# A change to a kernel

A Trainium2 kernel in raw Bass. Each change is traced through the code before it is run; then its result is given, and at the end why.

## The inputs

From the reference program:

~~~python
kernel_name = 'mk_sandwich_d1_jaxref_r8_5bbef2'
~~~

The reference program's inputs, by name, type and shape:

~~~text
L0_attn_hidden_states: float32 [1, 1024, 512]
L0_attn_in_proj_w: float32 [18560, 512]
L0_attn_conv_w: float32 [10240, 1, 4]
L0_attn_conv_b: float32 [10240]
L0_attn_dt_bias: float32 [128]
L0_attn_A_log: float32 [128]
L0_attn_D: float32 [128]
L0_attn_norm_weight: float32 [8192]
L0_attn_out_proj_w: float32 [512, 8192]
L0_ffn_W_gate: float32 [1376, 512]
L0_ffn_W_up: float32 [1376, 512]
L0_ffn_W_down: float32 [512, 1376]
~~~

## The kernel

This version passes the check below. Parts that the changes do not touch are left out, as marked.

~~~python
from contextlib import ExitStack
import concourse.bass as bass
from concourse import mybir
F32 = mybir.dt.float32
F32R = mybir.dt.float32r
BF16 = mybir.dt.bfloat16
ALU = mybir.AluOpType
ACT = mybir.ActivationFunctionType
P = 128
L = 1024
NC = L // P
HID = 512
# ... lines 13 to 15 left out
G = 8
TAPS = 4
UP = 4
# ... lines 19 to 21 left out
BANK = 512
EPS = 1e-5
DFF = 1376
FT = -(-DFF // P)
KR = 24
KS = KR + 12
def wait(eng, sem, value):
    if isinstance(value, int) and value <= 0:
        return
    eng.wait_ge(sem, value)
# ... lines 32 to 36 left out
        last = pe.matmul(out, w_lo[:, w], x_hi[:, kc, cols], start=False, stop=(kc == KC - 1))
# ... lines 38 to 42 left out
def build(nc, x, w_bcdt, w_main, w_ffn, w_down, bc_par, conv_par, norm_w, dt_bias, a_log,
          ident_c, tri_c, after_c, ones_c, rows_c, out):
    ctx = ExitStack()
    with ctx:
# ... lines 47 to 51 left out
        psum = ctx.enter_context(nc.psum_tensor("psum", [P, 8 * BANK], F32))
        def banks(b, n=1):
            return psum[:, b * BANK:(b + n) * BANK]
        xT_hi = sb("xT_hi", [P, KC, L], F32R)
        xT_lo = sb("xT_lo", [P, KC, L], F32R)
        acc = sb("acc", [P, NC, HID], F32)
# ... lines 58 to 83 left out
        f_bn, f_st, f_var, f_rstd, f_n1, f_add, f_xn = (
            sem("f_" + n) for n in ("bn", "st", "var", "rstd", "n1", "add", "xn"))
# ... lines 86 to 90 left out
def row_stats(dve, src, stats, mv, tiles, s_bn, s_st, count):
    for t in tiles:
        last = dve.bn_stats(stats[:, t, :], src(t))
    last.then_inc(s_bn, 1)
    dve.wait_ge(s_bn, count)
    for t in tiles:
        last = dve.bn_aggr(mv[:, t, :], stats[:, t, :])
    last.then_inc(s_st, 1)
def row_deviation(act, mv, rstd, eps_t, tiles, s_st, s_var, count):
    ts = slice(tiles[0], tiles[-1] + 1)
    act.wait_ge(s_st, count)
    act.activation(rstd[:, ts], mv[:, ts, 1], ACT.Sqrt, bias=eps_t[:, :]).then_inc(s_var, 1)
def normalise(dve, dst, src, mv, rstd, tiles, s_var, s_rstd, count, s_done):
    ts = slice(tiles[0], tiles[-1] + 1)
# ... lines 105 to 107 left out
    for t in tiles:
        dve.tensor_scalar(dst(t), src(t), mv[:, t, 0:1], rstd[:, t:t + 1], ALU.subtract, ALU.mult)\
# ... lines 110 to 117 left out
        last = pe.transpose(banks(4 + t % 4)[:, kc * P:(kc + 1) * P], src[:, t, kc * P:(kc + 1) * P], ident[:, :])
    last.then_inc(s_xt, 1)
def rows_hi(act, t, xT_hi, banks, s_xt, s_xh):
    act.wait_ge(s_xt, t + 1)
    act.activation(xT_hi[:, :, t * P:(t + 1) * P], banks(4 + t % 4).rearrange("p (k t) -> p k t", k=KC),
                   ACT.Copy).then_inc(s_xh, 1)
def rows_lo(dve, t, xT_hi, xT_lo, banks, s_xh, s_xl):
    dve.wait_ge(s_xh, t + 1)
    dve.tensor_tensor(xT_lo[:, :, t * P:(t + 1) * P], banks(4 + t % 4).rearrange("p (k t) -> p k t", k=KC),
                      xT_hi[:, :, t * P:(t + 1) * P].bitcast(F32), ALU.subtract).then_inc(s_xl, 1)
class Between:
    def __init__(self, a):
        self.acc, self.rows, self.mv, self.rstd, self.stats, self.eps_t = (
            a[n] for n in ("acc", "rows_sb", "mv", "rstd", "stats", "eps_t"))
        self.xT_hi, self.xT_lo, self.banks, self.ident = (a[n] for n in ("xT_hi", "xT_lo", "banks", "ident"))
        self.x, self.bn, self.st, self.var, self.rs, self.n1, self.added, self.xn = (
            a["f_" + n] for n in ("x", "bn", "st", "var", "rstd", "n1", "add", "xn"))
        self.xt, self.xh, self.xl = a["f_xt"], a["f_xh"], a["f_xl"]
    @staticmethod
    def count(norm, p):
        return 4 * (p // 2) + 2 * norm + p % 2 + 1
    def block_tile(self, t):
        return self.acc[:, t, :]
    def rows_tile(self, t):
        return self.rows[:, t, :]
    def vector_norm0(self, dve, half):
        pairs = (2 * half, 2 * half + 1)
        for p in pairs:
            row_stats(dve, self.block_tile, self.stats, self.mv, pair(p), self.bn, self.st, self.count(0, p))
        for p in pairs:
            normalise(dve, self.block_tile, self.block_tile, self.mv, self.rstd, pair(p), self.var, self.rs,
                      self.count(0, p), self.n1)
    def vector_norm1(self, dve, half):
        pairs = (2 * half, 2 * half + 1)
        for p in pairs:
            dve.wait_ge(self.added, p + 1)
            row_stats(dve, self.block_tile, self.stats, self.mv, pair(p), self.bn, self.st, self.count(1, p))
# ... lines 155 to 160 stand in the diff
        for p in (2 * half, 2 * half + 1):
            pool.wait_ge(self.x[p], 16)
            pool.wait_ge(self.n1, 2 * p + 2)
# ... lines 164 to 174 stand in the diff
        for t in range(4 * half, 4 * half + 4):
            transpose_rows(pe, t, self.rows, self.banks, self.ident, self.xn, self.xl, self.xt)
def ffn_split_hi(act, a, n, s_mm):
    act.wait_ge(a["f_raw"][n % 4], 16 * (n // 4 + 1))
    wait(act, s_mm, n - 1)
    act.activation(a["w_hi"][n % 2][:, :], a["w_raw"][n % 4][:, :], ACT.Copy).then_inc(a["f_hi"], 1)
def ffn_split_lo(dve, a, n):
    dve.wait_ge(a["f_hi"], n + 1)
    dve.tensor_tensor(a["w_lo"][n % 2][:, :], a["w_raw"][n % 4][:, :], a["w_hi"][n % 2][:, :].bitcast(F32),
                      ALU.subtract).then_inc(a["f_lo"], 1)
def prologue(nc, a):
    x, w_bcdt = a["x"], a["w_bcdt"]
    bcg_dram, acs_dram, banks, psum = a["bcg_dram"], a["acs_dram"], a["banks"], a["psum"]
    xT_hi, xT_lo, acc, ident, tri, ones = (a[n] for n in ("xT_hi", "xT_lo", "acc", "ident", "tri", "ones"))
    dts_dram, w_main = a["dts_dram"], a["w_main"]
    w_hi, w_lo, w_raw, hb, mv, rstd, eps_t, x_sb, stats = (
        a[n] for n in ("w_hi", "w_lo", "w_raw", "hb", "mv", "rstd", "eps_t", "rows_sb", "stats"))
    sums_mv, sums_st, half_st, rows_f = (a[n] for n in ("sums_mv", "sums_st", "half_st", "rows_f"))
    ctx = ExitStack()
    with ctx:
        def sb(name, shape, dt):
            return ctx.enter_context(nc.sbuf_tensor(name, shape, dt))
        def sem(name):
            return ctx.enter_context(nc.semaphore("p_" + name))
        xn = sb("pxn", [P, NC, HID], F32)
        after = sb("pafter", [P, P], F32)
        bias = sb("pbias", [P, 1], F32)
        alog_b = sb("palog", [P, HEADS], F32)
        zr = sb("pzr", [P, L], F32)
        e = sb("pe_", [P, L], F32)
        w1 = sb("pw1", [P, L], F32)
        ln = sb("pln", [P, L], F32)
        d = sb("pd", [P, L], F32)
        m0 = sb("pm0", [P, L], F32)
# ... lines 209 to 223 left out
        s_hi, s_lo, s_mm = sem("hi"), sem("lo"), sem("mm")
# ... lines 225 to 236 left out
        with nc.Block() as block:
            @block.sync
            def _(sp):
# ... lines 240 to 267 left out
                def group(g, tiles, before):
                    if tiles:
                        sp.wait_ge(s_lo, 2 * g + 3)
                        sp.dma_start(w_raw[0][:, :], w_bcdt[2 * g + 4]).then_inc(s_raw[0], 16)
                    if tiles == 2:
                        sp.wait_ge(s_lo, 2 * g + 4)
                        sp.dma_start(w_raw[1][:, :], w_bcdt[2 * g + 5]).then_inc(s_raw[1], 16)
                    if not tiles:
# ... lines 276 to 278 left out
                    if tiles:
# ... lines 280 to 286 left out
                    if tiles:
# ... lines 288 to 332 left out
            def split_hi(act, n, slot, raw_count):
                wait(act, s_raw[slot], 16 * raw_count)
                wait(act, s_mm, n - 1)
                act.activation(w_hi[slot][:, :], w_raw[slot][:, :], ACT.Copy).then_inc(s_hi, 1)
            def next_hi(act, n):
                act.wait_ge(a["hs_raw"][n], 16)
                act.wait_ge(s_mm, 2 * G + 1)
                act.activation(w_hi[n][:, :], w_raw[n][:, :], ACT.Copy).then_inc(a["hs_hi"], 1)
            def next_lo(dve, n):
                dve.wait_ge(a["hs_hi"], n + 1)
                dve.tensor_tensor(w_lo[n][:, :], w_raw[n][:, :], w_hi[n][:, :].bitcast(F32),
                                  ALU.subtract).then_inc(a["hs_lo"], 1)
            def split_lo(dve, n, slot):
                dve.wait_ge(s_hi, n + 1)
                dve.tensor_tensor(w_lo[slot][:, :], w_raw[slot][:, :], w_hi[slot][:, :].bitcast(F32),
                                  ALU.subtract).then_inc(s_lo, 1)
            @block.scalar
            def _(act):
# ... lines 351 to 361 left out
                split_hi(act, 0, 0, 1)
                high(1)
                split_hi(act, 1, 1, 1)
# ... lines 365 to 368 left out
                act.wait_ge(s_mm, 1)
# ... lines 370 to 372 left out
                split_hi(act, 2, 0, 2)
                act.wait_ge(s_soft, 2)
                act.activation(ln[:, :], w1[:, :], ACT.Ln).then_inc(s_act, 1)
                def dt_rows():
                    act.wait_ge(s_dtt, 1)
                    act.activation(dt_t[:, :, :], banks(0, 2).rearrange("p (c h) -> p c h", h=HEADS), ACT.Copy)\
                       .then_inc(s_dtv, 1)
                def decays():
# ... lines 381 to 388 left out
                    act.activation(part[0][:, :], banks(2, 2), ACT.Copy).then_inc(s_parta, 1)
                def last_tr():
                    act.wait_ge(s_tr, G)
                    act.wait_ge(s_stb, 16 * (G - 1))
                    act.activation(b_st[:, :, :], TR.rearrange("p (c n) -> p c n", n=P), ACT.Copy)\
                       .then_inc(s_tev, 1)
                def group(g, more, before, with_decays=False):
                    if before:
                        split_hi(act, 2 * g + 2, 0, g + 2)
                    for k in range(2):
                        m = 2 * g + k
                        act.wait_ge(s_mm, m + 2)
                        if k and not more:
                            next_hi(act, 0)
                        if not k and more:
                            split_hi(act, 2 * g + 3, 1, g + 2)
# ... lines 405 to 417 left out
                        if not k and before:
                            act.wait_ge(s_tr, g)
                            wait(act, s_stb, 16 * (g - 1))
                            act.activation(b_st[:, :, :], TR.rearrange("p (c n) -> p c n", n=P), ACT.Copy)\
# ... lines 422 to 436 left out
            def _(dve):
# ... lines 438 to 458 left out
                split_lo(dve, 0, 0)
                low(1)
                norm(3)
                split_lo(dve, 1, 1)
# ... lines 463 to 465 left out
                dve.wait_ge(s_mm, 1)
# ... lines 467 to 475 left out
                split_lo(dve, 2, 0)
                step(dve.tensor_scalar(d[:, :], w1[:, :], 1.0, None, ALU.subtract))
                step(dve.tensor_scalar(m0[:, :], d[:, :], 0.0, None, ALU.is_equal))
                step(dve.tensor_tensor(d[:, :], d[:, :], m0[:, :], ALU.add))
                def invert(h):
                    cols = slice(h * BANK, (h + 1) * BANK)
# ... lines 482 to 487 left out
                def cumulate():
                    a_dt()
                    dve.wait_ge(s_parta, 1)
                    dve.tensor_tensor(rest[:, :], banks(2, 2), part[0][:, :], ALU.subtract).then_inc(s_keep, 1)
                def tables():
# ... lines 493 to 497 left out
                    dve.tensor_tensor(part[2][:, :], rest[:, :], part[1][:, :], ALU.subtract).then_inc(s_keep, 1)
# ... lines 499 to 503 left out
                def group(g, more, before, chores=(None, None, None)):
                    if before:
                        split_lo(dve, 2 * g + 2, 0)
                    for k in range(2):
                        m = 2 * g + k
                        if not k and more:
                            split_lo(dve, 2 * g + 3, 1)
# ... lines 511 to 526 left out
                def mask_products(g):
                    dve.wait_ge(s_gm, g + 1)
                    wait(dve, s_stg, 16 * g)
# ... lines 530 to 547 left out
            def _(pe):
                pe.wait_ge(s_const, 16)
                def dt_half(h):
                    pe.wait_ge(s_xl, 4 * h + 4)
                    return project(pe, banks(h), w_hi[0], w_lo[0], xT_hi, xT_lo, slice(h * BANK, (h + 1) * BANK))
# ... lines 553 to 560 left out
                dt_half(1).then_inc(s_mm, 1)
# ... lines 562 to 567 left out
                def cumulate():
# ... lines 569 to 572 left out
                    for n in range(2):
                        last = pe.matmul(banks(2 + n), ones[:, :], fl[:, n * BANK:(n + 1) * BANK],
                                         start=True, stop=True)
                    last.then_inc(s_cum, 1)
                    for n in range(2):
                        last = pe.matmul(banks(n), after[:, :], fl[:, n * BANK:(n + 1) * BANK],
# ... lines 579 to 585 left out
                def proj(g, k):
                    n = 2 * g + k + 1
                    pe.wait_ge(s_lo, n + 1)
                    wait(pe, s_cv, 2 * g + k - 1)
                    for h in range(2):
                        last = project(pe, U[k][:, h * BANK:(h + 1) * BANK], w_hi[n0(k)], w_lo[n0(k)],
                                       xT_hi, xT_lo, slice(h * BANK, (h + 1) * BANK))
                    last.then_inc(s_mm, 1)
                def n0(k):
                    return 1 - k
                def transposes(g):
                    pe.wait_ge(s_silu, 2 * g + 1)
                    wait(pe, s_tev, g)
# ... lines 599 to 606 left out
                def b_c(g):
                    pe.wait_ge(s_silu, 2 * g + 2)
                    wait(pe, s_gmv, g)
# ... lines 610 to 618 left out
                def next_tile(n):
                    pe.wait_ge(a["hs_lo"], n + 1)
                    pe.wait_ge(s_cv, 2 * G - 1 + n)
                    for h in range(2):
                        last = project(pe, U[n][:, h * BANK:(h + 1) * BANK], w_hi[n], w_lo[n],
                                       xT_hi, xT_lo, slice(h * BANK, (h + 1) * BANK))
# ... lines 625 to 645 left out
def heads(nc, a):
# ... lines 647 to 649 left out
    x, hst, between = a["x"], a["rows_sb"], Between(a)
    xT_hi, xT_lo, acc, ident, ones = (a[n] for n in ("xT_hi", "xT_lo", "acc", "ident", "ones"))
    w_hi, w_lo, w_raw, hb, eps_t = (a[n] for n in ("w_hi", "w_lo", "w_raw", "hb", "eps_t"))
    ctx = ExitStack()
    with ctx:
# ... lines 655 to 671 left out
        g_hi = [sb(f"g_hi{s}", [P, BANK], F32R) for s in range(2)]
        g_lo = [sb(f"g_lo{s}", [P, BANK], F32R) for s in range(2)]
# ... lines 674 to 677 left out
        s_hi, s_lo, s_mm = a["hs_hi"], a["hs_lo"], a["hs_mm"]
# ... lines 679 to 687 left out
        s_ghi, s_glo, s_rp, s_rv, s_rq, s_rr, s_acc = (
# ... lines 689 to 696 left out
        AHEAD = 6
# ... lines 698 to 714 left out
        with nc.Block() as block:
            @block.sync
            def _(sp):
                def load_w(J, n):
                    src = n if n < 2 * UT else 2 * UT + (n - 2 * UT) % G
                    wait(sp, s_lo, JW * J + n - 3)
                    sp.dma_start(w_raw[n % 4][:, :], w_main[J, src]).then_inc(s_raw[n % 4], 16)
                def load_bcg(J, q, c):
                    wait(sp, s_yd, done8(J, q, max(c - 1, 0)))
                    sp.dma_start(bcg[c % 2][:, :, :, :], bcg_dram[c, :, UP * q:UP * q + UP, :, :])\
                      .then_inc(s_bcg[c % 2], 16)
                def unit(J, q):
                    first = UT * q
                    sp.wait_ge(a["s_pat"], 3)
                    wait(sp, s_yd, done8(J, q, 0))
# ... lines 730 to 745 left out
                def norm_group(J, loaded):
                    if not loaded:
                        for n in range(UP):
                            load_w(J, n)
                        wait(sp, s_skip, 8 * J)
                        sp.dma_start(cpar[:, :, :], a["conv_par"][J]).then_inc(s_cpar, 16)
                    wait(sp, s_yd, done8(J, 0, 0))
                    sp.dma_start(dts[:, :, :, :], dts_dram[J]).then_inc(s_dts, 16)
                    wait(sp, s_lo, JW * J)
# ... lines 755 to 765 left out
            def split_hi(act, J, n):
                s = n % 2
                act.wait_ge(s_raw[n % 4], 16 * (JW // 4) * J + 16 * (n // 4 + 1))
                wait(act, s_mm, JW * J + n - 1)
                if n < 2 * UT:
                    ins = act.activation(w_hi[s][:, :], w_raw[n % 4][:, :], ACT.Copy)
                else:
                    i = (n - 2 * UT) % G
                    ins = act.activation(w_hi[s][:, :], w_raw[n % 4][:, :], ACT.Copy, scale=nwt[:, i:i + 1])
                ins.then_inc(s_hi, 1)
            def split_lo(dve, J, n):
                s = n % 2
                dve.wait_ge(s_hi, JW * J + n + 1)
                if n < 2 * UT:
                    ins = dve.tensor_tensor(w_lo[s][:, :], w_raw[n % 4][:, :], w_hi[s][:, :].bitcast(F32),
                                            ALU.subtract)
                else:
                    i = (n - 2 * UT) % G
                    ins = dve.scalar_tensor_tensor(w_lo[s][:, :], w_raw[n % 4][:, :], nwt[:, i:i + 1],
                                                   w_hi[s][:, :].bitcast(F32), ALU.mult, ALU.subtract)
                ins.then_inc(s_lo, 1)
            @block.scalar
            def _(act):
                def evacuate(J, q, i):
                    act.wait_ge(s_tr, tile4(J, q, i) + 1)
                    if i == 0:
                        wait(act, s_xdt, done8(J, q, 0))
                        wait(act, s_xdec, done7(J, q, 0))
                    act.activation(hst[:, :, i * P:(i + 1) * P], TR.rearrange("p (c n) -> p c n", n=P), ACT.Copy)\
                       .then_inc(s_tev, 1)
                def abs_sums(J, q, c):
                    act.wait_ge(s_d, done8(J, q, c) + 1)
                    act.activation(D, D, ACT.Abs).then_inc(s_dabs, 1)
                def exp_sums(J, q, c):
                    wait(act, s_yd, done8(J, q, max(c - 1, 0)))
# ... lines 801 to 803 left out
                    if c:
                        wait(act, s_t1, done7(J, q, max(c - 2, 0)))
                        act.wait_ge(s_e, done7(J, q, c))
                        act.activation(edec[c % 2][:, :], EB, ACT.Exp).then_inc(s_eexp, 1)
                def evacuate_gate(J, q, j):
                    i = j // 2
                    if j % 2:
                        act.wait_ge(s_mm, JW * J + UT * q + UP + i + 1)
                    else:
                        act.wait_ge(s_g, tile4(J, q, i) + 1)
                        wait(act, s_sa, summed(J, 0, i) if q else 7 * J)
                        if q and i == 0:
                            act.wait_ge(s_xg, tile4(J, 0, 0) + 1)
                    act.activation(gate[:, i, (j % 2) * BANK:(j % 2 + 1) * BANK], GATE[j % 2], ACT.Copy)\
                       .then_inc(s_gev, 1)
                def gate_silu(J, q, i):
                    act.activation(gate[:, i, :], gate[:, i, :], ACT.Silu).then_inc(s_gs, 1)
                def square(J, q, i):
                    act.wait_ge(s_xg, tile4(J, q, i) + 1)
                    if q == 0 and i == 0:
                        wait(act, s_rp, J)
                        dst = sq_acc[:, :]
                    else:
                        dst = gate[:, i, :]
                    act.activation(dst, hsc[:, 4 * q + i, :], ACT.Square).then_inc(s_sq, 1)
                def unit(J, q, started):
                    first = UT * q
                    if q == 0:
                        if not started:
                            split_hi(act, J, 0)
                            split_hi(act, J, 1)
                        act.wait_ge(s_cpar, 16 * J + 16)
                    for i in range(UP):
                        m = tile4(J, q, i)
                        act.wait_ge(s_mm, JW * J + first + i + 1)
                        wait(act, s_tr, m - 1 if i >= 2 else tile4(J, q, 0))
                        wait(act, s_skip, m - 1 if i >= 2 else tile4(J, q, 0))
                        if i or not started:
                            act.activation(hb[i % 2][:, :], U[i % 2], ACT.Identity,
                                           bias=cpar[:, 4 * q + i, TAPS:TAPS + 1],
                                           scale=cpar[:, 4 * q + i, TAPS - 1:TAPS]).then_inc(s_tap, 1)
                        if i >= 2:
                            evacuate(J, q, i - 2)
                        split_hi(act, J, first + i + 2)
                        if q and i >= 2:
                            square(J, 0, i - 2)
                        if q:
                            if i == 0:
                                act.wait_ge(s_gev, done8(J, q, 0))
                                gate_silu(J, 0, 0)
# ... lines 854 to 863 stand in the diff
                    evacuate(J, q, UP - 1)
                    exp_sums(J, q, 0)
                    evacuate_gate(J, q, 1)
                    split_hi(act, J, first + UP + 2)
                    evacuate_gate(J, q, 2)
                    if q:
                        square(J, 0, UP - 2)
                        square(J, 0, UP - 1)
                    for c in range(NC):
                        if c + 1 < NC:
                            abs_sums(J, q, c + 1)
                            exp_sums(J, q, c + 1)
                        if c in FOLLOW:
                            evacuate_gate(J, q, FOLLOW[c])
                        if c in SPLIT:
                            if q and c == 4:
                                act.wait_ge(s_nwt, 16 * J + 16)
                            split_hi(act, J, first + UP + 3 + SPLIT[c])
                        if q and c in (5, 6):
                            product_hi(J, c - 5)
                def product_hi(J, k):
                    half, i = divmod(k, G)
                    wait(act, s_mm, JW * J + (2 * UT if k >= 2 else 0) + k - 1)
                    act.wait_ge(s_xg, tile4(J, 0, max(i, UP - 1)) + 1)
                    act.activation(g_hi[k % 2][:, :], hsc[:, i, half * BANK:(half + 1) * BANK], ACT.Copy)\
                       .then_inc(s_ghi, 1)
                def norm_group(J, started):
                    unit(J, 0, started)
                    unit(J, 1, False)
                    for k in range(-1, 2 * G):
                        if 2 <= k + 1 < 2 * G:
                            split_hi(act, J, 2 * UT + k + 1)
                            product_hi(J, k + 1)
                        if k == -1:
# ... lines 898 to 915 stand in the diff
                    if c == 0:
                        dve.wait_ge(s_tev, tile4(J, q, UP))
                        dve.wait_ge(s_dts, 16 * J + 16)
                    wait(dve, s_yd, done8(J, q, max(c - 1, 0)))
                    dve.tensor_tensor(pairs(xdt[c % 2][:, :]), pairs(hst[:, c, :]), by_head(0, c, q),
                                      ALU.mult).then_inc(s_xdt, 1)
                def decay_products(J, q, c):
                    dve.wait_ge(s_dexp, done8(J, q, c) + 1)
                    dve.wait_ge(s_bcg[c % 2], 16 * (8 * J + 4 * q + c // 2 + 1))
                    v = m_t[c % 2][:, :, :].rearrange("p r (i l) -> p r i l", i=UP)
                    dve.tensor_tensor(v, v, bcg[c % 2][:, :, 2, :].unsqueeze(1).to_broadcast([P, 2, UP, P]),
                                      ALU.mult).then_inc(s_m, 1)
                def gate_y(J, q, i):
                    if i == 0:
                        dve.wait_ge(s_y1, done8(J, q, NC))
                        dve.wait_ge(s_y2, done7(J, q, NC - 1))
# ... lines 932 to 944 stand in the diff
                        m = tile4(J, q, i)
                        dve.wait_ge(s_tap, m + 1)
                        for s in range(1, TAPS):
                            if started and not i:
                                break
                            dve.scalar_tensor_tensor(hb[i % 2][:, s:], U[i % 2][:, :L - s],
                                                     cpar[:, 4 * q + i, TAPS - 1 - s:TAPS - s],
                                                     hb[i % 2][:, s:], ALU.mult, ALU.add)\
                               .then_inc(s_taps[s - 1], 1)
                            if s < TAPS - 1:
                                dve.wait_ge(s_taps[s - 1], m + 1)
                        split_lo(dve, J, first + i + 2)
                        if q:
                            gate_y(J, 0, i)
                    scale_dt(J, q, 0)
                    decay_products(J, q, 0)
                    split_lo(dve, J, first + UP + 2)
                    dve.wait_ge(s_skip, tile4(J, q, UP))
                    for c in range(NC):
                        y = hsc[:, 4 * q:4 * q + UP, tok(c)]
                        if c + 1 < NC:
                            scale_dt(J, q, c + 1)
                        if c:
                            dve.wait_ge(s_yo, done7(J, q, c))
                            dve.wait_ge(s_eexp, done7(J, q, c))
                            wait(dve, s_y2, done7(J, q, c - 1))
                            dve.tensor_tensor(y_off[:, :], YO, edec[c % 2][:, :], ALU.mult).then_inc(s_t1, 1)
                        if c < NC - 1:
                            dve.wait_ge(s_s, done7(J, q, c + 1))
                            if c:
                                dve.wait_ge(s_carry, done6(J, q, c))
                                ins = dve.tensor_tensor(state[(c + 1) % 2][:, :], carried[:, :], ST, ALU.add)
                            else:
                                ins = dve.tensor_copy(state[1][:, :], ST)
# ... lines 979 to 985 left out
                            dve.wait_ge(s_y1, done8(J, q, c) + 1)
                            dve.wait_ge(s_t1, done7(J, q, c))
                            dve.tensor_tensor(y, y, y_off[:, :].rearrange("p (i l) -> p i l", i=UP), ALU.add)\
                               .then_inc(s_y2, 1)
                        if c in SPLIT:
                            split_lo(dve, J, first + UP + 3 + SPLIT[c])
                        if q and c in (5, 6):
                            product_lo(J, c - 5)
                def product_lo(J, k):
                    half, i = divmod(k, G)
                    dve.wait_ge(s_ghi, 16 * J + k + 1)
                    dve.tensor_tensor(g_lo[k % 2][:, :], hsc[:, i, half * BANK:(half + 1) * BANK],
                                      g_hi[k % 2][:, :].bitcast(F32), ALU.subtract).then_inc(s_glo, 1)
                def norm_group(J, started):
                    if not started:
                        split_lo(dve, J, 0)
                        split_lo(dve, J, 1)
                    if not started:
                        add_rows(J - 1, 1)
                    unit(J, 0, started)
                    unit(J, 1, False)
                    for k in range(-1, 2 * G):
                        if 2 <= k + 1 < 2 * G:
                            split_lo(dve, J, 2 * UT + k + 1)
                            product_lo(J, k + 1)
                        if 0 <= k + 1 < UP:
                            gate_y(J, 1, k + 1)
                        if k == AHEAD + 1:
                            dve.wait_ge(s_rp, J + 1)
                            dve.tensor_scalar(rs[:, :], banks(0)[:, 0:NC], 1.0 / (G * P), EPS,
                                              ALU.mult, ALU.add).then_inc(s_rv, 1)
                        if k == AHEAD + 4:
                            dve.wait_ge(s_rq, J + 1)
# ... lines 1019 to 1033 stand in the diff
                    if c == 0:
                        pool.wait_ge(s_tev, tile4(J, q, UP))
                        pool.wait_ge(s_dts, 16 * J + 16)
                    wait(pool, s_s, done7(J, q, max(c - 1, 0)))
                    pool.tensor_tensor(pairs(xdec[c % 2][:, :]), pairs(hst[:, c, :]), by_head(1, c, q),
                                       ALU.mult).then_inc(s_xdec, 1)
                def add_squares(J, q, i):
                    pool.wait_ge(s_sq, tile4(J, q, i) + 1)
                    wait(pool, s_sa, summed(J, q, i) - 1)
                    pool.tensor_tensor(sq_acc[:, :], sq_acc[:, :], gate[:, i, :], ALU.add).then_inc(s_sa, 1)
                def unit(J, q):
                    for i in range(UP):
                        if q and i == 3:
                            add_squares(J, 0, 1)
                        pool.wait_ge(s_silu, tile4(J, q, i) + 1)
                        if i == 0 and q == 0:
                            wait(pool, s_glo, 16 * J)
                        pool.tensor_tensor(hsc[:, 4 * q + i, :], hb[i % 2][:, :],
                                           cpar[:, 4 * q + i, TAPS + 1:TAPS + 2].to_broadcast([P, L]),
                                           ALU.mult).then_inc(s_skip, 1)
                    scale_decay(J, q, 0)
                    for c in range(NC - 1):
                        if c + 1 < NC - 1:
                            scale_decay(J, q, c + 1)
                        if q and c < 2:
                            add_squares(J, 0, c + 2)
                        if c:
                            pool.wait_ge(s_state, done7(J, q, c))
                            pool.tensor_tensor(pairs(carried[:, :]), pairs(state[c % 2][:, :]),
                                               by_head(2, c, q), ALU.mult).then_inc(s_carry, 1)
                def norm_group(J):
                    unit(J, 0)
                    unit(J, 1)
                    for i in range(UP):
# ... lines 1068 to 1077 left out
                between.gpsimd(pool, 0)
            @block.tensor
            def _(pe):
                def transposes(J, q, i):
# ... lines 1082 to 1085 left out
                    elif q == 0:
                        wait(pe, s_acc, 2 * J)
# ... lines 1088 to 1098 left out
                def sum_starts(J, q, c):
                    wait(pe, s_eexp, done7(J, q, c - 1))
                    pe.matmul(EB, half_st[:, :], sums_mv[:, :, tok(c)], start=True, stop=True).then_inc(s_e, 1)
                def hs_tile(J, q, i):
# ... lines 1103 to 1105 left out
                    elif q == 0:
                        wait(pe, s_acc, 2 * J - 1)
# ... lines 1108 to 1113 left out
                    for h in range(2):
                        last = project(pe, U[i % 2][:, h * BANK:(h + 1) * BANK], w_hi[n % 2], w_lo[n % 2],
                                       xT_hi, xT_lo, slice(h * BANK, (h + 1) * BANK))
                    last.then_inc(s_mm, 1)
                def gate_half(J, q, j):
# ... lines 1119 to 1122 left out
                    last = project(pe, GATE[s], w_hi[n % 2], w_lo[n % 2], xT_hi, xT_lo,
                                   slice(s * BANK, (s + 1) * BANK))
                    last.then_inc(s_mm if s else s_g, 1)
                def unit(J, q, started):
                    for i in range(UP):
# ... lines 1128 to 1131 left out
                        if i == 2:
                            pe.wait_ge(s_sums, 16 * 7 * (2 * J + q + 1))
                            wait(pe, s_dexp, done8(J, q, 0))
                            if q == 0:
                                wait(pe, s_acc, 2 * J)
# ... lines 1137 to 1143 left out
                    for c in range(NC):
                        b, s = bcg[c % 2], c % 2
                        pe.wait_ge(s_bcg[s], 16 * (8 * J + 4 * q + c // 2 + 1))
                        if c:
                            pe.wait_ge(s_state, done7(J, q, c))
                            wait(pe, s_t1, done7(J, q, c - 1))
# ... lines 1150 to 1177 left out
                def norm_group(J, started):
# ... lines 1179 to 1182 left out
                    for k in range(2 * G):
                        half, i = divmod(k, G)
# ... lines 1185 to 1187 left out
                        pe.wait_ge(s_glo, 16 * J + k + 1)
                        pe.wait_ge(s_lo, JW * J + 2 * UT + k + 1)
                        for t in range(4):
                            if k == 0 and t == 3:
                                pe.wait_ge(s_y1, done8(J, 1, NC))
                            last = out_rows(pe, banks(4 - 4 * half + t), g_hi[k % 2], g_lo[k % 2],
                                            w_hi[k % 2], w_lo[k % 2], tok(t), i == 0, i == G - 1)
                        last.then_inc(s_mm, 1)
                        if k == AHEAD:
# ... lines 1197 to 1206 left out
                pe.wait_ge(s_acc, 2 * G - 1)
                between.tensor(pe, 0)
def ffn(nc, a):
    w_ffn, w_down, out, banks = a["w_ffn"], a["w_down"], a["out"], a["banks"]
    xT_hi, xT_lo, acc, rows_sb = (a[n] for n in ("xT_hi", "xT_lo", "acc", "rows_sb"))
    w_hi, w_lo, w_raw, hb, mv, rstd, eps_t, stats = (
        a[n] for n in ("w_hi", "w_lo", "w_raw", "hb", "mv", "rstd", "eps_t", "stats"))
    between = Between(a)
    s_raw, s_lo, s_xl = a["f_raw"], a["f_lo"], a["f_xl"]
    ctx = ExitStack()
    with ctx:
        def sb(name, shape, dt):
            return ctx.enter_context(nc.sbuf_tensor(name, shape, dt))
        def sem(name):
            return ctx.enter_context(nc.semaphore("f_" + name))
        h_ff = sb("h_ff", [P, FT, L], F32)
        g_hi = [sb(f"fg_hi{s}", [P, BANK], F32R) for s in range(2)]
        g_lo = [sb(f"fg_lo{s}", [P, BANK], F32R) for s in range(2)]
        s_mm, s_silu, s_h, s_ghi, s_glo = (sem(n) for n in ("mm", "silu", "h", "ghi", "glo"))
        s_fin, s_obn, s_ost, s_ovar, s_orstd, s_on, s_sum, s_out = (
            sem(n) for n in ("fin", "obn", "ost", "ovar", "orstd", "on", "sum", "out"))
        NT = 2 * FT
        NW = NT + 2 * FT
        LAST = [[0, 1, 2, 3], [4], [5], [6], [7]]
        with nc.Block() as block:
            @block.sync
            def _(sp):
                for n in range(4, NW):
                    sp.wait_ge(s_lo, n - 3)
                    src = w_ffn[n] if n < NT else w_down[(n - NT) % FT]
                    sp.dma_start(w_raw[n % 4][:, :], src).then_inc(s_raw[n % 4], 16)
                for t in range(NC):
                    sp.wait_ge(s_sum, t + 1)
                    sp.dma_start(out[t * P:(t + 1) * P, :], rows_sb[:, t, :]).then_inc(s_out, 16)
                sp.wait_ge(s_out, 16 * NC)
            @block.gpsimd
            def _(pool):
                between.gpsimd(pool, 1)
            @block.scalar
            def _(act):
                def split_hi(n):
                    if n < NW:
# ... lines 1249 to 1269 stand in the diff
                    deviation(j)
            @block.vector
            def _(dve):
                def split_lo(n):
                    if n < NW:
                        ffn_split_lo(dve, a, n)
                def row_bank(t):
                    return banks(4 - 4 * (t // 4) + t % 4)
                def rows_tile(t):
                    return rows_sb[:, t, :]
                def last_stats(j):
                    if 1 <= j <= 3:
                        dve.wait_ge(s_fin, j)
                    else:
                        dve.wait_ge(s_mm, NT + (FT if j == 0 else 2 * FT))
                    row_stats(dve, row_bank, stats, mv, LAST[j], s_obn, s_ost, j + 1)
                def last_norm(j):
                    normalise(dve, rows_tile, row_bank, mv, rstd, LAST[j], s_ovar, s_orstd, j + 1, s_on)
                    for t in LAST[j]:
                        dve.wait_ge(s_on, t + 1)
                        dve.tensor_tensor(rows_sb[:, t, :], rows_sb[:, t, :], acc[:, t, :], ALU.add)\
# ... lines 1291 to 1310 stand in the diff
                        last_norm(0)
                last_stats(1)
                for j in range(2, 5):
                    last_stats(j)
                    last_norm(j - 1)
                last_norm(4)
            @block.tensor
            def _(pe):
                def tile_half(n, h):
                    return project(pe, banks(4 * (n // 2 % 2) + 2 * (n % 2) + h), w_hi[n % 2], w_lo[n % 2],
                                   xT_hi, xT_lo, slice(h * BANK, (h + 1) * BANK))
                pe.wait_ge(s_lo, 2)
                for k in range(2):
                    tile_half(k, 0)
                between.tensor(pe, 1)
                pe.wait_ge(s_xl, NC)
                for k in range(2):
                    tile_half(k, 1).then_inc(s_mm, 1)
                for n in range(2, NT):
                    pe.wait_ge(s_lo, n + 1)
# ... lines 1331 to 1339 stand in the diff
                        last = out_rows(pe, banks(4 - 4 * half + t), g_hi[k % 2], g_lo[k % 2], w_hi[k % 2],
                                        w_lo[k % 2], slice(t * P, (t + 1) * P), f == 0, f == FT - 1)
                        if k == 2 * FT - 1 and t < 3:
                            last.then_inc(s_fin, 1)
                    last.then_inc(s_mm, 1)
def kernel(**inputs):
    import numpy as np
    import concourse.bacc as bacc
    from concourse.bass_utils import run_bass_kernel_spmd
    a = {k.split("_", 1)[1]: np.asarray(v) for k, v in inputs.items()}
    inter, hid = HEADS * HD, HID
    wi = a["attn_in_proj_w"]
    def pairs_first(v):
        v = v.reshape((G, 2, 2, UP, HD) + v.shape[1:])
        v = v.transpose((0, 2, 3, 1, 4) + tuple(range(5, v.ndim)))
        return v.reshape((G, 2, UP, P) + v.shape[5:])
    def tiles(w):
        n = w.shape[0]
        return np.ascontiguousarray(w.reshape(n, P, KC, P).transpose(0, 3, 2, 1).reshape(n, P, KC * P))
    gate, hs, bc, dt = np.split(wi, [inter, 2 * inter, 2 * inter + 2 * G * P])
    bc = bc.reshape(2, G, P, hid).transpose(1, 0, 2, 3).reshape(2 * G, P, hid)
    w_bcdt = tiles(np.concatenate([dt[None], bc]))
    hs_t = tiles(pairs_first(hs).reshape(-1, P, hid)).reshape(G, 2, UP, P, KC * P)
    gate_t = tiles(pairs_first(gate).reshape(-1, P, hid)).reshape(G, 2, UP, P, KC * P)
    wo = pairs_first(np.ascontiguousarray(a["attn_out_proj_w"].T)).reshape(G, 1, 2 * UP, P, hid)
    w_main = np.concatenate([np.concatenate([hs_t, gate_t], 2).reshape(G, 2 * UT, P, hid), wo[:, 0]], 1)
    def channels(v):
        b = v[inter:].reshape(2, G, P, -1).swapaxes(0, 1).reshape(2 * G, P, -1)
        return b, pairs_first(v[:inter]).reshape(G, 2 * UP, P, -1).swapaxes(1, 2)
    bc_par, hs_par = channels(np.concatenate([a["attn_conv_w"].reshape(-1, TAPS), a["attn_conv_b"][:, None]], 1))
    d_par = pairs_first(np.repeat(a["attn_D"], HD)).reshape(G, 2 * UP, P, 1).swapaxes(1, 2)
    pad = FT * P - DFF
    wg = np.pad(a["ffn_W_gate"], ((0, pad), (0, 0))).reshape(FT, P, hid)
    wu = np.pad(a["ffn_W_up"], ((0, pad), (0, 0))).reshape(FT, P, hid)
    w_ffn = tiles(np.stack([wg, wu], 1).reshape(2 * FT, P, hid))
    w_down = np.ascontiguousarray(np.pad(a["ffn_W_down"].T, ((0, pad), (0, 0))).reshape(FT, P, hid))
# ... lines 1376 to 1403 left out
~~~

## The check

Each version is built for the chip and then run in the instruction-level simulator with its race detector on. The run must end, and the outputs must be finite and agree with the reference within bounds. A version can fail by a data race, a semaphore race, a deadlock, NaN or inf, wrong values, a read of memory that it has not written, or a refusal by the build. The simulator fills memory that was never written with NaN and refuses most reads of bytes that still belong to an earlier tile.

## Change 1, to the kernel above

~~~diff
--- before.py
+++ after.py
@@ -155,6 +155,7 @@
         for p in pairs:
             normalise(dve, self.rows_tile, self.block_tile, self.mv, self.rstd, pair(p), self.var, self.rs,
                       self.count(1, p), self.xn)
+    def vector_low(self, dve, half):
         for t in range(4 * half, 4 * half + 4):
             rows_lo(dve, t, self.xT_hi, self.xT_lo, self.banks, self.xh, self.xl)
     def gpsimd(self, pool, half):
@@ -164,11 +165,12 @@
             for t in pair(p):
                 last = pool.tensor_tensor(self.acc[:, t, :], self.acc[:, t, :], self.rows[:, t, :], ALU.add)
             last.then_inc(self.added, 1)
-    def scalar(self, act, half):
+    def scalar_deviations(self, act, half):
         for norm in range(2):
             for p in (2 * half, 2 * half + 1):
                 row_deviation(act, self.mv, self.rstd, self.eps_t, pair(p), self.st, self.var,
                               self.count(norm, p))
+    def scalar_high(self, act, half):
         for t in range(4 * half, 4 * half + 4):
             rows_hi(act, t, self.xT_hi, self.banks, self.xt, self.xh)
     def tensor(self, pe, half):
@@ -854,10 +856,9 @@
                             if i + 1 < UP:
                                 gate_silu(J, 0, i + 1)
                         if i == UP - 1:
+                            abs_sums(J, q, 0)
                             evacuate_gate(J, q, 0)
                             evacuate(J, q, i - 1)
-                        if i == UP - 1:
-                            abs_sums(J, q, 0)
                         act.wait_ge(s_cv, m + 1)
                         act.activation(hb[i % 2][:, :], hb[i % 2][:, :], ACT.Silu).then_inc(s_silu, 1)
                     act.activation(warm[:, :], eps_t[:, :], ACT.Exp)
@@ -898,18 +899,19 @@
                             act.wait_ge(s_gev, done8(J, 1, NC))
                         if 0 <= k + 1 < UP:
                             gate_silu(J, 1, k + 1)
-                        if 0 <= k < UP:
-                            square(J, 1, k)
+                        if 0 <= k - 1 < UP:
+                            square(J, 1, k - 1)
                         if k == AHEAD + 2:
                             act.wait_ge(s_rv, J + 1)
                             act.activation(rs[:, :], rs[:, :], ACT.Sqrt).then_inc(s_rq, 1)
                 norm_group(0, True)
                 with act.Fori(1, G) as J:
                     norm_group(J, False)
-                between.scalar(act, 0)
+                between.scalar_deviations(act, 0)
                 for n in range(2):
                     act.wait_ge(s_mm, JW * G - 1 + n)
                     ffn_split_hi(act, a, n, None)
+                between.scalar_high(act, 0)
             @block.vector
             def _(dve):
                 def scale_dt(J, q, c):
@@ -932,13 +934,14 @@
                     dve.wait_ge(s_gs, tile4(J, q, i) + 1)
                     y = hsc[:, 4 * q + i, :]
                     dve.tensor_tensor(y, y, gate[:, i, :], ALU.mult).then_inc(s_xg, 1)
-                def add_rows(J, half):
+                def add_rows(J, half, tiles=range(4)):
                     dve.wait_ge(s_mm, JW * J + 2 * UT + G * (half + 1))
-                    for t in range(4):
+                    for t in tiles:
                         row = 4 * half + t
                         last = dve.scalar_tensor_tensor(acc[:, row, :], banks(4 - 4 * half + t), rs[:, row:row + 1],
                                                         acc[:, row, :], ALU.mult, ALU.add)
-                    last.then_inc(s_acc, 1)
+                    if 3 in tiles:
+                        last.then_inc(s_acc, 1)
                 def unit(J, q, started):
                     first = UT * q
                     for i in range(UP):
@@ -1019,15 +1022,17 @@
                             dve.reciprocal(rs[:, :], rs[:, :]).then_inc(s_rr, 1)
                         if k == AHEAD + 5:
                             dve.wait_ge(s_rr, J + 1)
-                            add_rows(J, 0)
+                        if AHEAD + 5 <= k <= AHEAD + 8:
+                            add_rows(J, 0, [k - AHEAD - 5])
                 norm_group(0, True)
                 with dve.Fori(1, G) as J:
                     norm_group(J, False)
                 between.vector_norm0(dve, 0)
+                between.vector_norm1(dve, 0)
                 add_rows(G - 1, 1)
-                between.vector_norm1(dve, 0)
                 for n in range(2):
                     ffn_split_lo(dve, a, n)
+                between.vector_low(dve, 0)
             @block.gpsimd
             def _(pool):
                 def scale_decay(J, q, c):
@@ -1249,21 +1254,26 @@
                         ffn_split_hi(act, a, n, s_mm)
                 def deviation(j):
                     row_deviation(act, mv, rstd, eps_t, LAST[j], s_ost, s_ovar, j + 1)
-                between.scalar(act, 1)
+                between.scalar_deviations(act, 1)
+                between.scalar_high(act, 1)
+                def product_hi(k):
+                    half, f = divmod(k, FT)
+                    wait(act, s_mm, NT + k - 1 if k >= 2 else 0)
+                    act.wait_ge(s_h, f + 1)
+                    act.activation(g_hi[k % 2][:, :], h_ff[:, f, half * BANK:(half + 1) * BANK], ACT.Copy)\
+                       .then_inc(s_ghi, 1)
                 for f in range(FT):
+                    if f == FT - 1:
+                        product_hi(0)
+                        product_hi(1)
                     act.wait_ge(s_mm, 2 * f + 1)
                     split_hi(2 * f + 2)
                     wait(act, s_h, f - 1)
                     act.activation(hb[f % 2][:, :], banks(4 * (f % 2), 2), ACT.Silu).then_inc(s_silu, 1)
                     split_hi(2 * f + 3)
-                for k in range(2 * FT):
-                    half, f = divmod(k, FT)
-                    if k >= 2:
-                        split_hi(NT + k)
-                    wait(act, s_mm, NT + k - 1 if k >= 2 else 0)
-                    act.wait_ge(s_h, f + 1)
-                    act.activation(g_hi[k % 2][:, :], h_ff[:, f, half * BANK:(half + 1) * BANK], ACT.Copy)\
-                       .then_inc(s_ghi, 1)
+                for k in range(2, 2 * FT):
+                    split_hi(NT + k)
+                    product_hi(k)
                     if k == FT + 3:
                         deviation(0)
                 for j in range(1, 5):
@@ -1291,20 +1301,25 @@
                            .then_inc(s_sum, 1)
                 between.vector_norm0(dve, 1)
                 between.vector_norm1(dve, 1)
+                between.vector_low(dve, 1)
+                def product_lo(k):
+                    half, f = divmod(k, FT)
+                    dve.wait_ge(s_ghi, k + 1)
+                    dve.tensor_tensor(g_lo[k % 2][:, :], h_ff[:, f, half * BANK:(half + 1) * BANK],
+                                      g_hi[k % 2][:, :].bitcast(F32), ALU.subtract).then_inc(s_glo, 1)
                 for f in range(FT):
+                    if f == FT - 1:
+                        product_lo(0)
+                        product_lo(1)
                     split_lo(2 * f + 2)
                     split_lo(2 * f + 3)
                     dve.wait_ge(s_silu, f + 1)
                     dve.wait_ge(s_mm, 2 * f + 2)
                     dve.tensor_tensor(h_ff[:, f, :], hb[f % 2][:, :], banks(4 * (f % 2) + 2, 2), ALU.mult)\
                        .then_inc(s_h, 1)
-                for k in range(2 * FT):
-                    half, f = divmod(k, FT)
-                    if k >= 2:
-                        split_lo(NT + k)
-                    dve.wait_ge(s_ghi, k + 1)
-                    dve.tensor_tensor(g_lo[k % 2][:, :], h_ff[:, f, half * BANK:(half + 1) * BANK],
-                                      g_hi[k % 2][:, :].bitcast(F32), ALU.subtract).then_inc(s_glo, 1)
+                for k in range(2, 2 * FT):
+                    split_lo(NT + k)
+                    product_lo(k)
                     if k == FT + 2:
                         last_stats(0)
                     if k == FT + 4:
@@ -1331,9 +1346,10 @@
                     wait(pe, s_h, n // 2 - 1)
                     tile_half(n, 0)
                     tile_half(n, 1).then_inc(s_mm, 1)
-                pe.wait_ge(s_h, FT)
                 for k in range(2 * FT):
                     half, f = divmod(k, FT)
+                    if f == 0:
+                        pe.wait_ge(s_h, FT - 1 + half)
                     pe.wait_ge(s_glo, k + 1)
                     pe.wait_ge(s_lo, NT + k + 1)
                     for t in range(4):
~~~

### Trace

1. Hunks in order.
 - `Between`: `vector_norm1` loses its `rows_lo` loop to `vector_low`. `scalar` is split into `scalar_deviations` and `scalar_high`.
 - ACT `unit`: `abs_sums(J, q, 0)` goes ahead of `evacuate_gate(J, q, 0)` and `evacuate(J, q, 2)` (D, `s_d`, `s_dabs`).
 - ACT `norm_group`: second-half squares run one k later (gate, `s_sq`).
 - ACT tail of heads: FFN splits 0 and 1 come before `rows_hi`.
 - DVE `add_rows` takes `tiles`, and `s_acc` is incremented only with tile 3. The half-0 tiles run at k = 11, 12, 13, 14 instead of all at 11.
 - DVE tail: norm0, norm1, `add_rows(G - 1, 1)`, splits, `vector_low`.
 - FFN ACT and DVE: products 0 and 1 run at the top of f = 10.
 - FFN PE: the `s_h` wait is FT-1 for half 0 and FT for half 1.

2. FFN PE wait. FT = 11, NT = 22. Can product 0 overwrite a live bank? Half 0 writes `banks(4 + t)`, 4..7. Tile pair f = 9 used banks 4..7; its SiLU precedes its DVE multiply, whose `s_h` is 10. The wait at k = 0 is 10. Pair f = 10 sits in banks 0..3, which half 1 writes only after `s_h` >= 11. `product_hi(10)` waits `s_h` 11 itself. The banks are disjoint and closed by `pe.wait_ge(s_h, FT - 1 + half)`.

3. FFN early products. ACT reaches f = 10 after `split_hi(21)`. `product_hi(0)` and `(1)` need `s_h` 1 and 2, and fill fresh g slots. ACT then waits `s_mm` 21 and splits 22. DVE at f = 10 has `s_h` = 10, takes `s_ghi` 1 and 2, then waits `f_hi` 23. PE tiles 20 and 21 need `s_lo` 21 and 22, supplied at f = 9. No cycle appears. From k = 2, `split_hi(24)` waits `s_mm` 23 and `product_hi(2)` waits 22+1 = 23, both meaning product 0 is finished. At k = 21 the wait is 42, product 19 finished. DVE's `s_mm` 22 wait is monotone and PE is its only incrementer. `deviation(0)` at k = 14 still follows `last_stats(0)` at k = 13.

4. Squares one later. ACT at k = 4 first does `product_hi(5)`, needing products 0..3 done, then `square(J, 1, 3)`. PE's sum of squares stands at k = 6. `gate_y` signals `s_xg` before each square overwrites gate. ACT's `Sqrt` at k = 8 waits `s_rv`, given at DVE k = 7 after `s_rp`. The chain moves forward without a cycle.

5. `abs_sums` moved up. Can ACT block before something that PE needs to make D? PE's D matmul is in omitted lines; the printed `if i == 2:` holds the waits `s_sums`, `s_dexp` and `s_acc`. In both versions ACT waits for `s_d` before `silu(3)`, so D precedes transposes(3). The two passed-over evacuations release TR for transposes(3) and GATE[0] for a later half. The printed lines show no cycle; the exact PE place is not visible.

6. Heads tail, ACT and PE. ACT waits `s_mm` JW*G-1 and JW*G before filling `w_hi[0]` and `w_hi[1]`, so both slots are free. PE transposes go to banks 4..7 after `s_acc` 2G-1, which follows the tile 3 add; `add_rows(G - 1, 1)` reads banks 0..3. DVE norm1 waits on `added` from Pool and on `var` from ACT, neither of which needs the moved add. `vector_low` needs `s_xh`, from ACT after its splits. This closes.

7. DVE `add_rows` in slices. The `rs` read is ordered by `s_rr`, waited at k = 11. Banks 4..7 are not rewritten before `s_acc` as far as printed waits show. Who reads acc next? After the last group, k = 15 issues nothing on DVE (`2 <= 16 < 16` is false, and no other branch applies). Then `vector_norm0(dve, 0)` begins with `row_stats` on pair 0: `bn_stats` of acc tile 0, then tile 1, with no wait ahead of them. The first wait is `s_bn`, after both.

8. Is each acc write known complete by then? DVE's last waits are at k = 14: `s_hi` for split 2UT+15 and `s_ghi` for product 15. `product_hi(15)` waits `s_mm` 2UT+14, meaning PE product 13. That product waited for `s_glo` 14, the completion of `product_lo(13)`, issued at DVE k = 12. So everything up to `product_lo(13)` is proved complete. Tile 0's add (k = 11) is covered. Tile 1's add is issued at k = 12 after `product_lo(13)`, so it is not. Its completion would be shown only by `product_lo(14)` or `s_acc`, and DVE waits on nothing that follows from either before `bn_stats` of tile 1.

9. Before the change, all four adds stood at k = 11, ahead of `product_lo(13)`, and the same chain covered them. Tiles 2 and 3 now are read after `dve.wait_ge(s_bn, 1)`, which covers all earlier DVE work. Only acc tile 1 is exposed.

10. Does a same-engine read after write need a wait? The Trainium skill's VectorE page says DRAIN does not make it safe and that the compiler wants a semaphore. It also measures one intervening DVE op as removing the stale read, so the data would likely be right on silicon. The kernel nevertheless waits on DVE's own counts throughout: `s_taps`, `s_y1`, and `s_y2` before rewriting `y_off`. A detector that orders by semaphores would see tile 1 unordered.

11. Weighing. Deadlock, capacity and FFN bank reuse close. The one open place is acc tile 1: the k = 12 `scalar_tensor_tensor` write against the first `bn_stats` pair. It is independent of schedule as an ordering gap. The doubt is whether the detector counts distant same-queue accesses as ordered. The forecast is a reported data race on acc.

Verdict before the run: it fails with a data race (chance of passing: 38 in 100).

### Result

The version failed with a data race.

~~~text
RaceCondition: Single-core race (core 0)
READ(acc) without proper synchronization with prior op WRITE(acc) which is DVE instruction #1553, but this READ is only synchronized with DVE instructions through #1552.
Prior Instruction I-3676 : DVE TensorScalarPtr wait:S[h_mm]>=R[DVE_tmp_3624] out=[dt.float32@acc_set+512:[[4096, 128], [1, 512]]] in=[dt.float32@psum_set+2560:[[4096, 128], [1, 512]], dt.float32@rs_set+1:[[8, 128], [1, 1]], dt.float32@acc_set+512:[[4096, 128], [1, 512]]] op0=AluOpType.mult reverse0=False op1=AluOpType.add reverse1=False apply_transpose=False is_tensor_scalar_addr=False is_scalar_tensor_tensor=True is_tensor_tensor_scan=False negate_second_output=False 
Current Instruction I-3696 : DVE BNStats out=[dt.float32@stats_set+6:[[48, 128], [1, 6]]] in=[dt.float32@acc_set+512:[[4096, 128], [1, 512]]]  update:S[f_bn]++1
~~~

## Trying a fix

Steps 7 to 9 found it: the message's WRITE #1553 is the acc+512 `TensorScalarPtr` of tile 1, and the READ is `BNStats` at acc+512, synchronized only through #1552. DVE must wait for `s_acc` 2G-1. The tile 4 to 7 adds may likewise need 2G before the FFN statistics.

~~~diff
--- before.py
+++ after.py
@@ -1028,4 +1028,5 @@
                 with dve.Fori(1, G) as J:
                     norm_group(J, False)
+                dve.wait_ge(s_acc, 2 * G - 1)
                 between.vector_norm0(dve, 0)
                 between.vector_norm1(dve, 0)
@@ -1033,4 +1034,5 @@
                 for n in range(2):
                     ffn_split_lo(dve, a, n)
+                dve.wait_ge(s_acc, 2 * G)
                 between.vector_low(dve, 0)
             @block.gpsimd
~~~

G half-0 adds and G-1 half-1 adds have been issued at the first wait, so it can be met and covers tile 1. The last `add_rows` brings the count to 2G before the second wait. Both counts come from earlier DVE work, so neither wait can close a cycle. The remaining risk is a fault in the FFN part, which the first error may have hidden; its printed bank and slot counts close. Chance of passing: 86 in 100.

The patched version passed the check.

The pass bears out the wait for 2G-1: it cures the fault and keeps every moved line. It holds both `bn_stats` of the first pair until the tile 3 add is done, which is later than tile 1 alone requires. The cause's "likewise need 2G" is not shown: no message named tiles 4 to 7. The wait for 2G is more order than the reported fault needs. The patched version was not run on a chip.

## Why change 1 failed

The race shows the rule: DVE queue order alone does not order a write before a later read. Before the change all four adds stood at k = 11, ahead of `product_lo(13)`, the last operation that the chain of waits proved complete.

The VectorE page measured that one intervening DVE op removes the stale read. Seven stand between this add and its reader, so harm on a chip is unlikely; not run there.

The trace in hindsight. Step 8 decided it, with step 7 for the reader and step 9 for what protected the passing kernel. Step 8 is right in its conclusion but not in two details. `add_rows` at k = 14 also waits for `s_mm` 2·UT+8, which proves less than the chain it used. The completion of tile 1's add would also be shown by the `s_lo` count of `split_lo` 2·UT+14, which DVE does not wait on either.

The doubt left in step 11, whether distant accesses on one queue count as ordered, is settled for the checker on VectorE's queue: they do not. The pass of the patched version fits the closings of steps 2 to 6 in the simulator. Step 5 rested on left-out PE lines for the place of the D matmul, as did step 4 for the sum of squares at k = 6 and step 7 partly for banks 4..7.

To carry over. When in-place updates are spread over later loop trips, recount for each one which completion the reader's engine last waited on. An update issued after the last operation that this chain proves complete needs a wait or an explicit drain before its read that covers it, even with reader and writer on one VectorE queue. One wait may cover several updates, as the existing wait on `s_bn` did for tiles 2 and 3.
